# A change to a kernel

A Trainium2 kernel in raw Bass. Each change is traced through the code before it is run; then its result is given, and at the end why.

## The inputs

The reference program's inputs, by name, type and shape:

~~~text
x: float32 [625, 512]
src: int32 [20625]
dst: int32 [20625]
edge_attr_128: float32 [20625, 128]
L0_gnn_We1: float32 [128, 512]
L0_gnn_be1: float32 [512]
L0_gnn_We2: float32 [512, 512]
L0_gnn_be2: float32 [512]
L0_gnn_Wn1: float32 [512, 512]
L0_gnn_bn1: float32 [512]
L0_gnn_Wn2: float32 [512, 512]
L0_gnn_bn2: float32 [512]
L1_gnn_W_init: float32 [512, 512]
L1_gnn_W_fwd: float32 [3, 512, 512]
L1_gnn_W_bwd: float32 [3, 512, 512]
L1_gnn_W_self: float32 [3, 512, 1536]
L2_gnn_W: float32 [512, 512]
L2_gnn_b: float32 [512]
L3_gnn_W1: float32 [512, 256]
L3_gnn_b1: float32 [256]
L3_gnn_W2: float32 [256, 128]
L3_gnn_b2: float32 [128]
L3_gnn_W3: float32 [128, 128]
L3_gnn_b3: float32 [128]
L3_gnn_W4: float32 [512, 512]
L3_gnn_b4: float32 [512]
~~~

## The kernel

This version passes the check below. Parts that the changes do not touch are left out, as marked.

~~~python
from contextlib import ExitStack
import concourse.bass as bass
from concourse import mybir
F32 = mybir.dt.float32
F32R = mybir.dt.float32r
BF16 = mybir.dt.bfloat16
F16 = mybir.dt.float16
I32 = mybir.dt.int32
ALU = mybir.AluOpType
ACT = mybir.ActivationFunctionType
AX = mybir.AxisListType.X
P = 128
N = 625
C = 5
NC = N // C
NP = N + 1
HALF = (314, 312)
F = 512
K = F // P
E = 20625
R = 128
EP = 125
ET = E // EP
PAIR = 2 * P
STEPS = (E + C * (PAIR - 1)) // PAIR
TILES = 2 * STEPS
FOLDS = 6
PERM_FOLD = 9
PERM = PERM_FOLD * FOLDS
PERM_RING = 3
LIMB_BITS = P.bit_length() - 1
# ... lines 32 to 42 stand in the diff
    UNIT[_name], ACTS[_name] = _u, _a
    _u, _a = _u + _units, _a + _acts
LAYER_UNITS, LAYER_ACTS = 31, 26
NC_BYTES = C * F * 4
EPS = 1e-5
# ... lines 48 to 54 left out
class Step:
    def __init__(self, reg, c):
        self.reg, self.c = reg, c
    def at(self, k):
        return Step(self.reg, self.c + k)
    @property
    def slot(self):
        return self.c % 2
    def count(self, per, add=0):
        if self.reg is None:
            return per * self.c + add
        return self.reg * (2 * per) + (per * self.c + add)
# ... lines 67 to 70 left out
    def wait(self, eng, sem, per, add=0):
# ... lines 72 to 82 left out
def build(nc, a, out):
    with ExitStack() as ctx:
        def sem(name):
            return ctx.enter_context(nc.semaphore(name))
        base = (nc.sbuf_base + 63) // 64 * 64
        end = nc.sbuf_usable_end
        ctx.enter_context(nc.sbuf_tensor("arena", [P, end - base - 64], mybir.dt.uint8))
        size = {F32: 4, F32R: 4, I32: 4, BF16: 2, F16: 2}
        class Region:
            def __init__(self, at):
                self.at = at
            def __call__(self, name, shape, dt):
# ... lines 95 to 97 left out
                t = nc.alloc_sbuf_tensor_at(name, shape, dt, offset=self.at)
                self.at += (n + 31) // 32 * 32
                assert self.at <= end, (name, self.at, end)
                return t
        keep = Region(base)
        x_res = keep("x_res", [NC, C, F], F32)
# ... lines 104 to 110 left out
        stats = keep("stats", [NC, C, 6], F32)
# ... lines 112 to 120 left out
        w_hi = [keep(f"w_hi{i}", [P, K, F], F32R) for i in range(3)]
        w_raw = [Region(keep.at + i * K * F * 4)(f"w_raw{i}", [P, K, F], F32) for i in range(3)]
        w_lo = [keep(f"w_lo{i}", [P, K, F], F32R) for i in range(3)]
# ... lines 124 to 189 left out
        before = pre("before", [P, P], F32)
# ... lines 191 to 216 left out
        h_hi = node("h_hi", [NC, C, F], F32R)
        h_lo = node("h_lo", [NC, C, F], F32R)
        ht_hi = node("ht_hi", [P, K, NP], F32R)
        ht_lo = node("ht_lo", [P, K, NP], F32R)
# ... lines 221 to 233 left out
        ps = ctx.enter_context(nc.psum_tensor("ps", [P, 8, 512], F32))
# ... lines 235 to 237 left out
        x_in, edges_in, small_in, h_saved = sem("x_in"), sem("edges_in"), sem("small_in"), sem("h_saved")
        consts_ready = sem("consts_ready")
        ln_stats, ln_act, ln_coef = sem("ln_stats"), sem("ln_act"), sem("ln_coef")
# ... lines 241 to 260 left out
        filled, freed, act_done = sem("filled"), sem("freed"), sem("act_done")
# ... lines 262 to 264 left out
        rdeg_ready, scaled_x, rows_part = sem("rdeg_ready"), sem("scaled_x"), sem("rows_part")
        counts_ready, ranks_read = sem("counts_ready"), sem("ranks_read")
        z_lo_ready, split_g = sem("z_lo_ready"), sem("split_g")
# ... lines 268 to 272 left out
        def _(sp):
# ... lines 274 to 279 left out
            sp.dma_start(x_res[:], a["x"].rearrange("(c p) f -> p c f", p=NC)).then_inc(x_in, 16)
# ... lines 281 to 291 left out
            def load_factors(m):
                sp.wait_ge(split_lo, m * K)
                for part, w in enumerate((a["fold_a"], a["fold_b"])):
                    sp.dma_start(stage[:, part], w[bass.ds(m, 1)].rearrange("m p (k f) -> p (m k) f", k=K)).then_inc(stage_in, 16)
# ... lines 296 to 312 left out
            for j, source in enumerate(sources):
                if j == 0:
                    sp.wait_ge(filled, UNIT["aggT"] + 1)
# ... lines 316 to 321 left out
            sp.wait_ge(freed, UNIT["h1T"])
            sp.dma_start(row_b[:], a["b4"].to_broadcast([P, F])).then_inc(bias4_in, 16)
            out3 = out.rearrange("(c p) f -> c p f", p=NC)
            for c in range(C):
                sp.wait_ge(freed, UNIT["last"] + c + 1)
                sp.dma_start(out3[c], x_res[:, c]).then_inc(out_saved, 16)
            sp.wait_ge(out_saved, 16 * C)
        @block.gpsimd
        def _(pool):
# ... lines 331 to 344 left out
            pool.affine_select(out=ident[:], in_=ident[:], compare_op=ALU.not_equal, fill=1.0,
                               base=0, pattern=[[-1, P]], channel_multiplier=1).then_inc(consts_ready, 1)
            pool.affine_select(out=before[:], in_=ones32[:], compare_op=ALU.is_gt, fill=0.0,
# ... lines 348 to 358 left out
            def pick_edges(t):
                t.wait(pool, rT_mm, 1, -1)
                pool.tensor_copy(edge_picks[t.slot][:], table[:, bass.ds(t.count(2), 2), 0]).then_inc(picked, 1)
            def pick_nodes(t):
                t.wait(pool, msg_ready, 2, -2)
                pool.tensor_copy(node_picks[t.slot][:], table[:, bass.ds(t.count(2), 2), 2]).then_inc(picked, 1)
            def gather_edges(t):
                for j in range(2):
                    pool.indirect_dma_start(
                        rbf[t.slot][:, j], None, a["edge"],
                        bass.IndirectOffsetOnAxis(ap=edge_picks[t.slot][:, j:j + 1], axis=0)).then_inc(rbf_in[t.slot], 16)
            def gather_nodes(t):
                for j in range(2):
                    pool.indirect_dma_start(
                        xg[t.slot][:, j], None, h_dram,
                        bass.IndirectOffsetOnAxis(ap=node_picks[t.slot][:, j:j + 1], axis=0)).then_inc(xg_in[t.slot], 16)
            def silu_lo(t):
                s = t.slot
                pool.wait_ge(s_hi_ready, t.count(1, 1))
                t.wait(pool, feat_mm, 2, -2)
                pool.tensor_tensor(s_lo[s][:], s32[:], s_hi[s][:], op=ALU.subtract).then_inc(s_lo_ready, 1)
# ... lines 380 to 391 left out
            def edge_step(t):
                def within(k):
                    return t.reg is not None or t.c + k < STEPS
                if within(3):
                    pick_edges(t.at(3))
                if within(1):
                    pick_nodes(t.at(1))
                    pool.wait_ge(picked, t.count(2, 6) if within(3) else t.c + STEPS + 2)
                    silu_lo(t.at(1))
                if within(1):
                    gather_nodes(t.at(1))
                if within(3):
                    gather_edges(t.at(3))
            steps(pool, STEPS, edge_step)
            pool.wait_ge(flushed, 2 * STEPS)
            for m in (adj_hi[1], adj_lo[1], ht_hi, ht_lo):
                pool.memset(m[:, :, N:NP].bitcast(F32), 0.0).then_inc(pads_ready, 1)
            pool.wait_ge(small_in, 80)
            for c in range(C):
                pool.tensor_tensor(x_res[:, c], x_res[:, c], h32[:, c], op=ALU.add).then_inc(res_ready, 1)
            for c in range(C):
                pool.wait_ge(res_ready, c + 1)
# ... lines 414 to 421 stand in the diff
                pool.wait_ge(filled, UNIT["layer2"] + 16)
                for c in range(C):
                    d = slice(c * NC, c * NC + NC)
                    pool.tensor_tensor(diag[:, 0, c], adj_hi[0][:, c, d], adj_lo[0][:, c, d],
                                       op=ALU.add).then_inc(adj_self, 1)
# ... lines 427 to 434 left out
                for c in range(C):
                    d = slice(c * NC, c * NC + NC)
                    pool.tensor_tensor(adj_lo[0][:, c, d], diag[:, 1, c], adj_hi[0][:, c, d],
                                       op=ALU.subtract).then_inc(adj_self, 1)
            for j in range(3 * (LAYERS + 1)):
                if j == 3 * LAYERS:
# ... lines 441 to 443 left out
                pool.wait_ge(filled, free[j])
                pool.tensor_copy(w_hi[j % 3][:].rearrange("p k f -> p (k f)"), wstage[:]).then_inc(w_split, 1)
                pool.wait_ge(w_split, 2 * j + 1)
                pool.tensor_tensor(w_lo[j % 3][:].rearrange("p k f -> p (k f)"), wstage[:],
                                   w_hi[j % 3][:].rearrange("p k f -> p (k f)"), op=ALU.subtract).then_inc(w_split, 1)
        @block.scalar
        def _(act):
            act.wait_ge(consts_ready, 11)
            def norm(k):
                act.wait_ge(ln_stats, 2 * C * (k + 1))
                act.activation(std[:], mv[:, :, 1], ACT.Sqrt, bias=eps_col[0:NC, :]).then_inc(ln_act, 1)
                act.wait_ge(ln_coef, 2 * (k + 1))
                for c in range(C):
                    act.activation(h32[:, c], x_res[:, c], ACT.Relu, bias=shift[:, c:c + 1],
                                   scale=rstd[:, c:c + 1]).then_inc(ln_act, 1)
            def weights_high(start, end):
                for i in range(start, end):
# ... lines 461 to 464 left out
                    act.activation(WEIGHTS[i][0][:], WEIGHTS[i][2][:], ACT.Copy).then_inc(weights_hi, 1)
            def fold(m):
                act.wait_ge(stage_in, (m + 1) * 32)
                wait_rounds(act, fold_mm, m, K)
                for k in range(K):
                    act.activation(fold_hi[:, :, k], stage[:, :, k], ACT.Copy).then_inc(split_hi, 1)
                if isinstance(m, int):
                    weights_high(0, 2)
                    norm(0)
                    act.wait_ge(limbs_ready, 1)
                for u in range(K):
                    for i in range(PERM_UNIT[u], PERM_UNIT[u + 1]):
                        act.wait_ge(hots_made, (m * PERM_FOLD + i) * 3 + 2)
                        for part in (1, 2):
                            act.activation(marked[i % PERM_RING][:, part], hot_hi[i % PERM_RING][:], ACT.Copy,
                                           scale=limb[:, part, bass.ds(m * PERM_FOLD + i, 1)]).then_inc(marks_made, 1)
# ... lines 481 to 483 left out
                    act.activation(folded[:, u], ps[:, 1 + u], ACT.Copy).then_inc(fold_ev, 1)
# ... lines 485 to 487 left out
            def rows_hi(t):
                s = t.slot
                act.wait_ge(rT_mm, t.count(1, 1))
                t.wait(act, z1_mm, 2, -2)
                act.activation(rT_hi[s][:], ps[:, 0, 0:PAIR], ACT.Copy).then_inc(rT_hi_ready, 1)
            def silu(t):
                s = t.slot
                t.wait(act, s_lo_ready, 1)
                t.wait(act, s_hi_ready, 1)
                for u in range(K):
                    act.wait_ge(z1_mm, t.count(2, u // 2 + 1))
                    act.activation(s32[:, u], ps[:, 1 + u // 2, (u % 2) * PAIR:(u % 2) * PAIR + PAIR],
# ... lines 500 to 502 left out
                act.activation(s_hi[s][:], s32[:], ACT.Copy).then_inc(s_hi_ready, 1)
            def message_hi(t, j):
                s = t.slot
                act.wait_ge(msg_ready, t.count(2, j + 1))
                t.wait(act, scat_mm, 2, -2)
                act.activation(m_hi[s][:, j], msg[j][:], ACT.Copy).then_inc(m_hi_ready, 1)
# ... lines 509 to 513 left out
            def edge_step(t):
                if t.reg is not None or t.c + 1 < STEPS:
                    silu(t.at(1))
                if t.reg is not None or t.c + 2 < STEPS:
                    rows_hi(t.at(2))
# ... lines 519 to 521 left out
            def copy_units(stage_name, n, view, func=ACT.Copy):
                for i in range(n):
                    act.wait_ge(filled, UNIT[stage_name] + i + 1)
                    dst, src = view(i)
                    act.activation(dst, src, func).then_inc(act_done, 1)
            def bank(u):
                return ps[:, u % 8]
            def turned(stage_name):
                return lambda c: (ht_hi[:, :, c * NC:c * NC + NC],
                                  bank(UNIT[stage_name] + c)[:, 0:K * NC].rearrange("p (k n) -> p k n", k=K))
            act.wait_ge(flushed, 2 * STEPS)
            copy_units("aggT", C, turned("aggT"))
            for i in range(2 * K):
                u = UNIT["mlp1"] + i
                g, half, w = i // 2, i % 2, HALF[i % 2]
                cols = slice(half * HALF[0], half * HALF[0] + w)
                act.wait_ge(filled, u + 1)
                if i >= 2:
                    act.wait_ge(freed, u - 1)
                act.activation(z32[:, i % 2, 0:w], bank(u)[:, 0:w], ACT.Silu, bias=bn1[:, g:g + 1]).then_inc(act_done, 1)
                act.wait_ge(act_done, ACTS["mlp1"] + 2 * i + 1)
                act.activation(s1_hi[:, g, cols], z32[:, i % 2, 0:w], ACT.Copy).then_inc(act_done, 1)
            act.activation(adj_hi[0][:], acc3, ACT.Copy).then_inc(act_done, 1)
            def adjT_hi(i):
                j, part = i // 2, i % 2
                cols = slice(0, 4 * NC) if part == 0 else slice(4 * NC, N)
                w = 4 * NC if part == 0 else NC
                return adj_hi[1][:, j, cols], bank(UNIT["adjT"] + i)[0:NC, 0:w]
# ... lines 550 to 565 stand in the diff
                for i in range(16):
                    d, f, half, w = i // 8, i % 8 // 2, i % 2, HALF[i % 2]
                    cols = slice(half * HALF[0], half * HALF[0] + w)
                    act.wait_ge(freed, count(i + 1))
# ... lines 570 to 579 stand in the diff
            act.wait_ge(deg_step, 5)
            act.activation(root_col[:], deg_col[:], ACT.Sqrt).then_inc(deg_root, 1)
            norm(2)
            copy_units("h2T", C, turned("h2T"))
            for c in range(C):
                act.wait_ge(freed, UNIT["lin2"] + c + 1)
                act.activation(h_hi[:, c], g32[:, c], ACT.Copy, scale=dinv_col[:, 0, c:c + 1]).then_inc(act_done, 1)
            for half in range(2):
                act.wait_ge(freed, UNIT["sumrow"] + half + 1)
                cols = slice(half * HALF[0], half * HALF[0] + HALF[half])
                act.activation(root_row[:, cols], deg_row[:, cols], ACT.Sqrt).then_inc(act_done, 1)
            norm(3)
            copy_units("h3T", C, turned("h3T"))
            def conv(name, lin, f0, chunks):
                for c in range(C):
                    act.wait_ge(filled, UNIT[lin] + c + 1)
                    w = chunks * P
                    act.activation(h_hi[:, c, 0:w], bank(UNIT[lin] + c)[0:NC, 0:w], ACT.Copy,
                                   scale=dinv_col[:, 1, c:c + 1]).then_inc(act_done, 1)
                for i in range(2 * chunks):
# ... lines 600 to 605 left out
                    act.activation(relu32[:, i % 2, 0:w], z32[:, i % 2, 0:w], ACT.Relu,
                                   bias=conv_bias[:, f:f + 1]).then_inc(act_done, 1)
                    act.wait_ge(act_done, ACTS[name] + 2 * i + 1)
                    act.activation(ht_hi[:, f, cols], relu32[:, i % 2, 0:w], ACT.Copy).then_inc(act_done, 1)
            conv("conv_a", "lin_a", 0, 2)
            conv("conv_b", "lin_b", 2, 1)
            conv("conv_c", "lin_c", 3, 1)
        @block.tensor
        def _(pe):
            def three(outp, left, right, start, stop):
                (lh, ll), (rh, rl) = left, right
                pe.matmul(outp, lh, rh, start=start, stop=False)
                pe.matmul(outp, lh, rl, start=False, stop=False)
                return pe.matmul(outp, ll, rh, start=False, stop=stop)
            pe.wait_ge(consts_ready, 12)
            pe.wait_ge(counts_ready, 1)
            pe.matmul(ps[0:EP, 0, 0:C], before[0:EP, 0:EP], counts32[:], start=True, stop=True).then_inc(rank_mm, 1)
            pe.matmul(ps[0:EP, 1, 0:C], ones32[0:EP, 0:EP], counts32[:], start=True, stop=True).then_inc(rank_mm, 1)
            pe.wait_ge(ranks_read, 1)
            def fold(m):
                for u in range(K):
                    wait_rounds(pe, fold_ev, m, K, u + 1 - K)
                    for k in range(K):
# ... lines 629 to 632 left out
                        mm = three(ps[:, 1 + u], (fold_hi[:, 0, k, f], fold_lo[:, 0, k, f]),
                                   (fold_hi[:, 1, k], fold_lo[:, 1, k]), k == 0, k == K - 1)
                    mm.then_inc(fold_mm, 1)
                    for i in range(PERM_UNIT[u], PERM_UNIT[u + 1]):
                        pe.wait_ge(hots_made, (m * PERM_FOLD + i) * 3 + 3)
                        pe.wait_ge(marks_made, (m * PERM_FOLD + i) * 2 + 2)
                        pe.matmul(ps[:, 5, 0:3 * TILES], hot_lo[i % PERM_RING][:],
# ... lines 640 to 647 left out
            def turn_rows(t):
                s = t.slot
                pe.wait_ge(rbf_in[s], t.rounds(32))
                t.wait(pe, rT_lo_ready, 1)
                pe.transpose(ps[:, 0, 0:P], rbf[s][:, 0], ident[:])
                pe.transpose(ps[:, 0, P:PAIR], rbf[s][:, 1], ident[:]).then_inc(rT_mm, 1)
            def first_layer(t):
                s = t.slot
# ... lines 656 to 658 left out
                for u in range(K):
                    f = slice(u * P, u * P + P)
                    mm = three(ps[:, 1 + u // 2, (u % 2) * PAIR:(u % 2) * PAIR + PAIR],
                               (we1_hi[:, f], we1_lo[:, f]), (rT_hi[s][:], rT_lo[s][:]), True, True)
                    if u % 2:
                        mm.then_inc(z1_mm, 1)
            def second_layer(t, j):
                s = t.slot
# ... lines 667 to 670 left out
                for k in range(K):
                    mm = three(ps[:, 3 + j], (s_hi[s][:, k, e], s_lo[s][:, k, e]),
                               (we2_hi[:, k], we2_lo[:, k]), k == 0, k == K - 1)
                mm.then_inc(feat_mm, 1)
            def scatter(t):
                s = t.slot
# ... lines 677 to 680 left out
                for j in range(2):
                    pe.matmul(ps[0:NC, 5], oh_src[s][:, j, 0:NC], m_hi[s][:, j], start=j == 0, stop=False)
                    mm = pe.matmul(ps[0:NC, 5], oh_src[s][:, j, 0:NC], m_lo[s][:, j], start=False, stop=j == 1)
                mm.then_inc(scat_mm, 1)
                t.wait(pe, flushed, 2)
                for j in range(2):
                    pe.matmul(ps[0:NC, 6], oh_srcb[s][:, j, 0:NC], oh_dst[s][:, j, 0:512], start=j == 0, stop=j == 1)
                for j in range(2):
                    mm = pe.matmul(ps[0:NC, 7, 0:NP - 512], oh_srcb[s][:, j, 0:NC], oh_dst[s][:, j, 512:NP],
                                   start=j == 0, stop=j == 1)
                mm.then_inc(scat_mm, 1)
# ... lines 692 to 696 left out
            def edge_step(t):
                if t.reg is not None or t.c + 1 < STEPS:
                    first_layer(t.at(1))
                second_layer(t, 0)
                if t.reg is not None or t.c + 2 < STEPS:
                    turn_rows(t.at(2))
                second_layer(t, 1)
                if t.reg is not None or t.c > 0:
                    scatter(t.at(-1))
            steps(pe, STEPS, edge_step)
            scatter(Step(None, STEPS - 1))
            def unit(u):
                if u >= 8:
                    pe.wait_ge(freed, u - 7)
                return ps[:, u % 8]
            def turn(stage_name, src, ready, *need):
                for c in range(C):
                    pe.wait_ge(ready, need[0] + c if len(need) == 1 else need[0])
                    b = unit(UNIT[stage_name] + c)
                    for k in range(K):
                        mm = pe.transpose(b[:, k * NC:k * NC + NC], src(c, k), ident[0:NC, 0:NC])
                    mm.then_inc(filled, 1)
            def halves(i):
                w = HALF[i % 2]
                return slice((i % 2) * HALF[0], (i % 2) * HALF[0] + w), w
# ... lines 722 to 737 stand in the diff
            turn("aggT", lambda c, k: agg3[:, c, k * P:k * P + P], flushed, 2 * STEPS, 0)
            pe.wait_ge(pads_ready, 4)
            pe.wait_ge(act_done, ACTS["aggT"] + C)
            pe.wait_ge(freed, UNIT["aggT"] + C)
            for i in range(2 * K):
                g = slice(i // 2 * P, i // 2 * P + P)
                cols, w = halves(i)
                b = unit(UNIT["mlp1"] + i)
                for k in range(K):
# ... lines 747 to 755 stand in the diff
                    mm = three(b[0:NC], (s1_hi[:, k, n], s1_lo[:, k, n]), (w_hi[1][:, k], w_lo[1][:, k]),
                               k == 0, k == K - 1)
                mm.then_inc(filled, 1)
            for j in range(C):
                n = slice(j * NC, j * NC + NC)
                for part in range(2):
                    b = unit(UNIT["adjT"] + 2 * j + part)
                    for c in (range(4) if part == 0 else [4]):
                        at = c * NC if part == 0 else 0
# ... lines 765 to 784 stand in the diff
                    cols, w = halves(i)
                    b = unit(UNIT["degrow"] + 2 * d + i)
                    for c in range(C):
                        pe.matmul(b[:, 0:w], ones[0:NC, :], adj_hi[d][:, c, cols], start=c == 0, stop=False)
                        mm = pe.matmul(b[:, 0:w], ones[0:NC, :], adj_lo[d][:, c, cols], start=False, stop=c == C - 1)
                    mm.then_inc(filled, 1)
            def layer(l, last):
                def count(n):
                    return l * LAYER_UNITS + (UNIT["layer0"] + n)
# ... lines 794 to 800 stand in the diff
                    b = layer_unit(i)
                    fs = slice(f * P, f * P + P)
                    for c in range(C):
                        mm = three(b[:, 0:w], (h_hi[:, c, fs], h_lo[:, c, fs]),
# ... lines 805 to 812 stand in the diff
                            pe.wait_ge(z_lo_ready, l * 16 + 8 * m)
                        for k in range(K):
# ... lines 815 to 840 stand in the diff
            for i in range(2):
                cols, w = halves(i)
                b = unit(UNIT["sumrow"] + i)
                for c in range(C):
                    pe.matmul(b[:, 0:w], ones[0:NC, :], adj_hi[0][:, c, cols], start=c == 0, stop=False)
# ... lines 846 to 883 stand in the diff
                dve.wait_ge(ln_act, (1 + C) * k + 1)
                dve.reciprocal(rstd[:], std[:]).then_inc(ln_coef, 1)
                dve.wait_ge(ln_coef, 2 * k + 1)
                dve.scalar_tensor_tensor(out=shift[:], in0=mv[:, :, 0], scalar=-1.0, in1=rstd[:],
                                         op0=ALU.mult, op1=ALU.mult).then_inc(ln_coef, 1)
# ... lines 889 to 901 left out
            link(dve.tensor_tensor(member[:], reach[:, 0:C], reach[:, 1:C + 1], op=ALU.subtract))
# ... lines 903 to 907 left out
            link(dve.tensor_scalar(total_i[:], ps[0:EP, 1, 0:C], float(PAIR - 1), None, ALU.add))
# ... lines 909 to 912 left out
            link(dve.tensor_tensor(first[:], upto[:], chunks_f[:], op=ALU.subtract))
            link(dve.scalar_tensor_tensor(out=offset[:], in0=first[:], scalar=float(PAIR), in1=ps[0:EP, 0, 0:C],
# ... lines 915 to 946 left out
            def weights_low(start, end):
                for i in range(start, end):
                    high, low, raw = WEIGHTS[i]
                    dve.wait_ge(weights_hi, i + 1)
                    dve.tensor_tensor(low[:], raw[:], high[:], op=ALU.subtract).then_inc(weights_lo, 1)
            def fold(m):
                wait_rounds(dve, fold_mm, m, K)
                for k in range(K):
                    dve.wait_ge(split_hi, m * K + k + 1)
                    dve.tensor_tensor(fold_lo[:, :, k], stage[:, :, k], fold_hi[:, :, k],
                                      op=ALU.subtract).then_inc(split_lo, 1)
# ... lines 958 to 964 stand in the diff
                        dve.wait_ge(perm_mm, m * PERM_FOLD + (i - PERM_RING + 1))
                    dve.tensor_scalar(hot_lo[i % PERM_RING][:], iota_d[0:EP, 0:P], slot_lo[:, col], None,
                                      ALU.is_equal).then_inc(hots_made, 1)
                    dve.tensor_scalar(hot_hi[i % PERM_RING][:], iota_d[0:EP, 0:TILES], slot_hi[:, col], None,
# ... lines 969 to 978 left out
            perm3 = ps[:, 5, 0:3 * TILES].rearrange("p (b t) -> p b t", b=3)
# ... lines 980 to 988 left out
            for field, part in enumerate((perm_e[:], perm_i[:, 2], perm3[:, 2])):
                dve.tensor_tensor(table[:, :, field], table[:, :, field], part, op=ALU.add).then_inc(table_ready, 1)
# ... lines 991 to 997 left out
            def rows_lo(t):
                s = t.slot
                dve.wait_ge(rT_hi_ready, t.count(1, 1))
                dve.tensor_tensor(rT_lo[s][:], ps[:, 0, 0:PAIR], rT_hi[s][:], op=ALU.subtract).then_inc(rT_lo_ready, 1)
            def edge_feature(t, j):
                dve.wait_ge(feat_mm, t.count(2, j + 1))
                t.wait(dve, msg_ready, 2, j - 1)
                dve.tensor_tensor(feat[j][:], ps[:, 3 + j], row_a[:], op=ALU.add).then_inc(feat_ready, 1)
            def message(t, j):
                s = t.slot
# ... lines 1008 to 1011 left out
            def message_lo(t, j):
                s = t.slot
                dve.wait_ge(m_hi_ready, t.count(2, j + 1))
                dve.tensor_tensor(m_lo[s][:, j], msg[j][:], m_hi[s][:, j], op=ALU.subtract).then_inc(m_lo_ready, 1)
            def one_hots(t):
                s = t.slot
# ... lines 1018 to 1026 left out
            def flush(t):
# ... lines 1028 to 1032 left out
                dve.tensor_tensor(agg, ps[0:NC, 5], agg, op=ALU.add).then_inc(flushed, 1)
                dve.wait_ge(scat_mm, t.count(2, 2))
                t.wait(dve, flushed, 2)
                dve.tensor_tensor(adj, ps[0:NC, 6:8].rearrange("p b n -> p (b n)")[:, 0:NP], adj,
# ... lines 1037 to 1040 left out
            def edge_step(t):
# ... lines 1042 to 1044 left out
                if t.reg is not None or t.c + 2 < STEPS:
                    rows_lo(t.at(2))
# ... lines 1047 to 1049 left out
                if t.reg is not None or t.c > 0:
                    flush(t.at(-1))
# ... lines 1052 to 1057 left out
            def turned_lo(name):
                for c in range(C):
                    n = slice(c * NC, c * NC + NC)
                    dve.wait_ge(act_done, ACTS[name] + c + 1)
                    dve.tensor_tensor(ht_lo[:, :, n],
                                      bank(UNIT[name] + c)[:, 0:K * NC].rearrange("p (k n) -> p k n", k=K),
                                      ht_hi[:, :, n], op=ALU.subtract).then_inc(freed, 1)
            turned_lo("aggT")
            for i in range(2 * K):
                cols, w = halves(i)
                dve.wait_ge(act_done, ACTS["mlp1"] + 2 * i + 2)
                dve.tensor_tensor(s1_lo[:, i // 2, cols], z32[:, i % 2, 0:w], s1_hi[:, i // 2, cols],
                                  op=ALU.subtract).then_inc(freed, 1)
            for c in range(C):
# ... lines 1072 to 1078 stand in the diff
                dve.wait_ge(act_done, ACTS["adjT"] + 1 + i + 1)
# ... lines 1080 to 1099 stand in the diff
                    dve.wait_ge(filled, UNIT["degrow"] + 2 * d + i + 1)
                    dve.tensor_scalar(z32[:, i, 0:w], bank(UNIT["degrow"] + 2 * d + i)[:, 0:w], 1.0, None,
                                      ALU.max).then_inc(freed, 1)
                for i in range(2):
                    cols, w = halves(i)
                    dve.wait_ge(freed, UNIT["degrow"] + 2 * d + i + 1)
# ... lines 1106 to 1115 left out
            def layer(l, last):
                def count(n):
                    return l * LAYER_UNITS + (UNIT["layer0"] + n)
                def acts(n):
                    return l * LAYER_ACTS + (ACTS["layer0"] + n)
                def scale(i):
                    d = i // 8
                    cols, w = halves(i)
                    dve.wait_ge(filled, count(i + 1))
# ... lines 1125 to 1128 left out
                    dve.tensor_tensor(z32[:, i % 2, 0:w], ps[:, i % 8, 0:w], rdeg[d][:, cols], op=ALU.mult).then_inc(freed, 1)
                def low(i):
                    cols, w = halves(i)
                    d, f = i // 8, i % 8 // 2
                    dve.wait_ge(act_done, acts(i + 1))
                    dve.tensor_tensor(z_lo[d][:, f, cols], z32[:, i % 2, 0:w], z_hi[d][:, f, cols],
                                      op=ALU.subtract).then_inc(z_lo_ready, 1)
                scale(0)
                for i in range(1, 16):
                    scale(i)
                    low(i - 1)
                low(15)
                if last:
                    for c in range(C):
# ... lines 1143 to 1157 stand in the diff
                dve.wait_ge(filled, UNIT["lin2"] + c + 1)
                dve.tensor_tensor(g32[:, c], bank(UNIT["lin2"] + c)[0:NC], row_a[0:NC], op=ALU.add).then_inc(freed, 1)
            for c in range(C):
                dve.wait_ge(freed, UNIT["lin2"] + c + 1)
                dve.wait_ge(act_done, ACTS["lin2"] + c + 1)
                dve.scalar_tensor_tensor(out=h_lo[:, c], in0=g32[:, c], scalar=dinv_col[:, 0, c:c + 1],
                                         in1=h_hi[:, c], op0=ALU.mult, op1=ALU.subtract).then_inc(split_g, 1)
            for c in range(C):
                dve.wait_ge(filled, UNIT["conv2"] + c + 1)
# ... lines 1167 to 1180 stand in the diff
            dve.wait_ge(bias4_in, 16)
            dve.wait_ge(ln_act, 4 * (1 + C))
            for c in range(C):
                dve.tensor_tensor(x_res[:, c], x_res[:, c], row_b[0:NC], op=ALU.add).then_inc(scaled_x, 1)
            turned_lo("h3T")
            def conv(lin, name, f0, chunks):
                for c in range(C):
                    w = chunks * P
                    dve.wait_ge(act_done, ACTS[lin] + c + 1)
                    dve.scalar_tensor_tensor(out=h_lo[:, c, 0:w], in0=bank(UNIT[lin] + c)[0:NC, 0:w],
                                             scalar=dinv_col[:, 1, c:c + 1], in1=h_hi[:, c, 0:w],
                                             op0=ALU.mult, op1=ALU.subtract).then_inc(freed, 1)
                for i in range(2 * chunks):
                    cols, w = halves(i)
                    f = f0 + i // 2
                    dve.wait_ge(filled, UNIT[name] + i + 1)
                    if i >= 2:
                        dve.wait_ge(act_done, ACTS[name] + 2 * i - 3)
                    dve.tensor_tensor(z32[:, i % 2, 0:w], bank(UNIT[name] + i)[:, 0:w], dinv_row[:, cols],
                                      op=ALU.mult).then_inc(scaled, 1)
                    dve.wait_ge(act_done, ACTS[name] + 2 * i + 2)
                    dve.tensor_tensor(ht_lo[:, f, cols], relu32[:, i % 2, 0:w], ht_hi[:, f, cols],
                                      op=ALU.subtract).then_inc(freed, 1)
            conv("lin_a", "conv_a", 0, 2)
            conv("lin_b", "conv_b", 2, 1)
            conv("lin_c", "conv_c", 3, 1)
            dve.wait_ge(scaled_x, 2 * C)
            for c in range(C):
                dve.wait_ge(filled, UNIT["last"] + c + 1)
                dve.tensor_tensor(x_res[:, c], bank(UNIT["last"] + c)[0:NC], x_res[:, c], op=ALU.add).then_inc(freed, 1)
def kernel(**inputs):
# ... lines 1212 to 1219 left out
    for l in range(LAYERS):
        t = w_self[l].T
        selfw.append(packed(t[0:F]))
# ... lines 1223 to 1227 left out
    data = {
# ... lines 1229 to 1235 left out
        "lin2": packed(g["L2_gnn_W"].T), "b2": g["L2_gnn_b"].reshape(1, F),
# ... lines 1237 to 1249 left out
~~~

## The check

Each version is built for the chip and then run in the instruction-level simulator with its race detector on. The run must end, and the outputs must be finite and agree with the reference within bounds. A version can fail by a data race, a semaphore race, a deadlock, NaN or inf, wrong values, a read of memory that it has not written, or a refusal by the build. The simulator fills memory that was never written with NaN and refuses most reads of bytes that still belong to an earlier tile.

## Change 1, to the kernel above

~~~diff
--- before.py
+++ after.py
@@ -32,11 +32,23 @@
 LIMB_SHIFT, LIMB_MASK = 4, 15
 LAYERS = 3
 W1C, W2C, W3C = 256, 128, 128
-UNITS = [("aggT", 5, 5), ("mlp1", 8, 16), ("mlp2", 5, 0), ("adjT", 10, 11), ("h1T", 5, 5), ("init", 5, 5),
-         ("initT", 10, 5), ("degrow", 4, 0), ("layer0", 31, 26), ("layer1", 31, 26), ("layer2", 21, 16),
+UNITS = [("aggT", 5, 5), ("mlp1", 8, 16), ("mlp2", 5, 0), ("adjT", 10, 11), ("h1T", 5, 5), ("init", 15, 10),
+         ("degrow", 4, 0), ("layer0", 31, 26), ("layer1", 31, 26), ("layer2", 21, 16),
          ("h2T", 5, 5), ("lin2", 5, 5), ("conv2", 5, 0), ("sumrow", 2, 2), ("h3T", 5, 5), ("lin_a", 5, 5),
          ("conv_a", 4, 8), ("lin_b", 5, 5), ("conv_b", 2, 4), ("lin_c", 5, 5), ("conv_c", 2, 4), ("last", 5, 0)]
 PERM_UNIT = [PERM_FOLD * u // K for u in range(K + 1)]
+WOVEN, OUT_AT, TURN_AT = [], [0] * C, [0] * C
+_at = 0
+for _c in range(C + 1):
+    if _c < C:
+        WOVEN.append(("out", _c, _at))
+        OUT_AT[_c] = _at
+        _at += 1
+    if _c > 0:
+        WOVEN.append(("turn", _c - 1, _at))
+        TURN_AT[_c - 1] = _at
+        _at += 2
+OUT_END, WOVEN_UNITS = OUT_AT[C - 1] + 1, _at
 UNIT, ACTS = {}, {}
 _u = _a = 0
 for _name, _units, _acts in UNITS:
@@ -414,8 +426,8 @@
                 pool.tensor_tensor(x_res[:, c], x_res[:, c], row_b[0:NC], op=ALU.add).then_inc(res_ready, 1)
             pool.wait_ge(act_done, ACTS["adjT"] + 1)
             pool.tensor_tensor(adj_lo[0][:], acc3, adj_hi[0][:], op=ALU.subtract).then_inc(adj_split, 1)
-            layer_end = [UNIT[f"layer{l}"] + 16 + C for l in range(LAYERS)]
-            free = [UNIT["mlp1"] + 8, UNIT["mlp2"] + C, UNIT["init"] + C]
+            layer_end = [UNIT[f"layer{l}"] + 16 + (OUT_END if l < LAYERS - 1 else C) for l in range(LAYERS)]
+            free = [UNIT["mlp1"] + 8, UNIT["mlp2"] + C, UNIT["init"] + OUT_END]
             for l in range(LAYERS):
                 free += [layer_end[l]] * 3
             def add_loops():
@@ -550,16 +562,17 @@
             norm(1)
             copy_units("adjT", 2 * C, adjT_hi)
             copy_units("h1T", C, turned("h1T"))
-            def node_rows(unit):
-                return lambda c: (h_hi[:, c], bank(unit + c)[0:NC, :])
-            copy_units("init", C, node_rows(UNIT["init"]), ACT.Relu)
-            def turned_hi(unit, count):
-                for c in range(C):
-                    act.wait_ge(filled, count(2 * c + 1))
-                    act.activation(ht_hi[:, :, c * NC:c * NC + NC],
-                                   ps[:, (unit + 2 * c) % 8, 0:K * NC].rearrange("p (k n) -> p k n", k=K),
-                                   ACT.Copy).then_inc(act_done, 1)
-            turned_hi(UNIT["initT"], lambda n: UNIT["initT"] + n)
+            def out_and_turned(count, bank_of):
+                for what, c, at in WOVEN:
+                    act.wait_ge(filled, count(at + 1))
+                    b = bank_of(at)
+                    if what == "out":
+                        act.activation(h_hi[:, c], b[0:NC], ACT.Relu).then_inc(act_done, 1)
+                    else:
+                        act.activation(ht_hi[:, :, c * NC:c * NC + NC],
+                                       b[:, 0:K * NC].rearrange("p (k n) -> p k n", k=K),
+                                       ACT.Copy).then_inc(act_done, 1)
+            out_and_turned(lambda n: UNIT["init"] + n, lambda n: bank(UNIT["init"] + n))
             def layer(l, last):
                 def count(n):
                     return l * LAYER_UNITS + (UNIT["layer0"] + n)
@@ -570,10 +583,7 @@
                     act.activation(z_hi[d][:, f, cols], z32[:, i % 2, 0:w], ACT.Copy).then_inc(act_done, 1)
                 if last:
                     return
-                for c in range(C):
-                    act.wait_ge(filled, count(17 + c))
-                    act.activation(h_hi[:, c], ps[0:NC, (16 + c) % 8], ACT.Relu).then_inc(act_done, 1)
-                turned_hi(21, lambda n: count(21 + n))
+                out_and_turned(lambda n: count(16 + n), lambda n: ps[:, (16 + n) % 8])
             with act.Fori(0, LAYERS - 1) as l:
                 layer(l, False)
             layer(LAYERS - 1, True)
@@ -722,16 +732,20 @@
             def ht(k, c):
                 n = slice(c * NC, c * NC + NC)
                 return ht_hi[:, k, n], ht_lo[:, k, n]
-            def linear(stage_name, slot, width, at=0, ks=range(K)):
+            def linear(stage_name, slot, width, need, at=0, ks=range(K)):
                 ks = list(ks)
                 hi = w_hi[slot][:].rearrange("p k f -> p (k f)")
                 lo = w_lo[slot][:].rearrange("p k f -> p (k f)")
                 for c in range(C):
+                    pe.wait_ge(act_done, need(c)[0])
+                    pe.wait_ge(freed, need(c)[1])
                     b = unit(UNIT[stage_name] + c)
                     for n, k in enumerate(ks):
                         w = slice(at + n * width, at + n * width + width)
                         mm = three(b[0:NC, 0:width], ht(k, c), (hi[:, w], lo[:, w]), n == 0, n == len(ks) - 1)
                     mm.then_inc(filled, 1)
+            def after_turn(stage_name):
+                return lambda c: (ACTS[stage_name] + c + 1, UNIT[stage_name] + c + 1)
             pe.wait_ge(flushed, 2 * STEPS)
             pe.wait_ge(weights_hi, len(WEIGHTS))
             pe.wait_ge(weights_lo, len(WEIGHTS))
@@ -747,9 +761,10 @@
                     mm = three(b[:, 0:w], (w_hi[0][:, k, g], w_lo[0][:, k, g]),
                                (ht_hi[:, k, cols], ht_lo[:, k, cols]), k == 0, k == K - 1)
                 mm.then_inc(filled, 1)
-            pe.wait_ge(act_done, ACTS["mlp1"] + 4 * K)
-            pe.wait_ge(freed, UNIT["mlp1"] + 2 * K)
             for c in range(C):
+                last = 2 * K - 1 if c < 2 else 2 * K
+                pe.wait_ge(act_done, ACTS["mlp1"] + 2 * last)
+                pe.wait_ge(freed, UNIT["mlp1"] + last)
                 n = slice(c * NC, c * NC + NC)
                 b = unit(UNIT["mlp2"] + c)
                 for k in range(K):
@@ -765,20 +780,25 @@
                         mm = pe.transpose(b[0:NC, at:at + NC], acc3[:, c, n], ident[0:NC, 0:NC])
                     mm.then_inc(filled, 1)
             turn("h1T", lambda c, k: h32[:, c, k * P:k * P + P], ln_act, 2 * (1 + C) - C + 1)
-            pe.wait_ge(act_done, ACTS["h1T"] + C)
-            pe.wait_ge(freed, UNIT["h1T"] + C)
-            linear("init", 2, F)
-            def turn_split(count, unit_of):
-                for c in range(C):
+            def out_and_turn(count, unit_of, out_chunk):
+                for what, c, at in WOVEN:
+                    if what == "out":
+                        out_chunk(c, unit_of(at)).then_inc(filled, 1)
+                        continue
+                    pe.wait_ge(freed, count(OUT_AT[c] + 1))
                     for part, src in enumerate((h_hi, h_lo)):
-                        b = unit_of(2 * c + part)
+                        b = unit_of(at + part)
                         for k in range(K):
                             mm = pe.transpose(b[:, k * NC:k * NC + NC],
                                               src[:, c, k * P:k * P + P].bitcast(F32), ident[0:NC, 0:NC])
                         mm.then_inc(filled, 1)
-            pe.wait_ge(act_done, ACTS["init"] + C)
-            pe.wait_ge(freed, UNIT["init"] + C)
-            turn_split(None, lambda n: unit(UNIT["initT"] + n))
+            def init_chunk(c, b):
+                pe.wait_ge(act_done, ACTS["h1T"] + c + 1)
+                pe.wait_ge(freed, UNIT["h1T"] + c + 1)
+                for k in range(K):
+                    mm = three(b[0:NC], ht(k, c), (w_hi[2][:, k], w_lo[2][:, k]), k == 0, k == K - 1)
+                return mm
+            out_and_turn(lambda n: UNIT["init"] + n, lambda n: unit(UNIT["init"] + n), init_chunk)
             pe.wait_ge(adj_split, 1)
             for d in range(2):
                 for i in range(2):
@@ -794,7 +814,7 @@
                 def layer_unit(n):
                     pe.wait_ge(freed, count(n - 6 if n < 8 else n - 7))
                     return ps[:, n % 8]
-                pe.wait_ge(freed, count(0))
+                pe.wait_ge(freed, count(OUT_END - WOVEN_UNITS))
                 for i in range(16):
                     d, f = i // 8, i % 8 // 2
                     cols, w = halves(i)
@@ -805,8 +825,7 @@
                                    (adj_hi[d][:, c, cols], adj_lo[d][:, c, cols]), c == 0, c == C - 1)
                     mm.then_inc(filled, 1)
                 pe.wait_ge(w_split, (l + 1) * 6)
-                for c in range(C):
-                    b = layer_unit(16 + c)
+                def out_chunk(c, b):
                     n = slice(c * NC, c * NC + NC)
                     for m in range(3):
                         if c == 0 and m:
@@ -815,26 +834,28 @@
                             left = ht(k, c) if m == 0 else (z_hi[m - 1][:, k, n], z_lo[m - 1][:, k, n])
                             mm = three(b[0:NC], left, (w_hi[m][:, k], w_lo[m][:, k]),
                                        m == 0 and k == 0, m == 2 and k == K - 1)
-                    mm.then_inc(filled, 1)
-                if not last:
-                    pe.wait_ge(freed, count(16 + C))
-                    turn_split(None, lambda n: layer_unit(21 + n))
+                    return mm
+                if last:
+                    for c in range(C):
+                        out_chunk(c, layer_unit(16 + c)).then_inc(filled, 1)
+                else:
+                    out_and_turn(lambda n: count(16 + n), lambda n: layer_unit(16 + n), out_chunk)
+            pe.wait_ge(freed, UNIT["layer0"])
             with pe.Fori(0, LAYERS - 1) as l:
                 layer(l, False)
             layer(LAYERS - 1, True)
             pe.wait_ge(freed, UNIT["h2T"])
             turn("h2T", lambda c, k: h32[:, c, k * P:k * P + P], ln_act, 3 * (1 + C) - C + 1)
-            pe.wait_ge(act_done, ACTS["h2T"] + C)
-            pe.wait_ge(freed, UNIT["h2T"] + C)
             pe.wait_ge(w_split, 2 * 3 * LAYERS + 2)
-            linear("lin2", 0, F)
-            pe.wait_ge(act_done, ACTS["lin2"] + C)
-            pe.wait_ge(split_g, C)
+            linear("lin2", 0, F, after_turn("h2T"))
             pe.wait_ge(adj_self, 3 * C + 1)
             for c in range(C):
                 n = slice(c * NC, c * NC + NC)
                 b = unit(UNIT["conv2"] + c)
                 for q in range(C):
+                    if c == 0:
+                        pe.wait_ge(act_done, ACTS["lin2"] + q + 1)
+                        pe.wait_ge(split_g, q + 1)
                     mm = three(b[0:NC], (adj_hi[0][:, q, n], adj_lo[0][:, q, n]), (h_hi[:, q], h_lo[:, q]),
                                q == 0, q == C - 1)
                 mm.then_inc(filled, 1)
@@ -846,38 +867,36 @@
                     mm = pe.matmul(b[:, 0:w], ones[0:NC, :], adj_lo[0][:, c, cols], start=False, stop=c == C - 1)
                 mm.then_inc(filled, 1)
             turn("h3T", lambda c, k: h32[:, c, k * P:k * P + P], ln_act, 4 * (1 + C) - C + 1)
-            pe.wait_ge(act_done, ACTS["h3T"] + C)
-            pe.wait_ge(freed, UNIT["h3T"] + C)
             pe.wait_ge(w_split, 2 * 3 * LAYERS + 4)
             def conv(lin, name, f0, chunks):
-                pe.wait_ge(act_done, ACTS[lin] + C)
-                pe.wait_ge(freed, UNIT[lin] + C)
                 for i in range(2 * chunks):
                     fs = slice(i // 2 * P, i // 2 * P + P)
                     cols, w = halves(i)
                     b = unit(UNIT[name] + i)
                     for c in range(C):
+                        if i == 0:
+                            pe.wait_ge(act_done, ACTS[lin] + c + 1)
+                            pe.wait_ge(freed, UNIT[lin] + c + 1)
                         mm = three(b[:, 0:w], (h_hi[:, c, fs], h_lo[:, c, fs]),
                                    (adj_hi[0][:, c, cols], adj_lo[0][:, c, cols]), c == 0, c == C - 1)
                     mm.then_inc(filled, 1)
-                pe.wait_ge(act_done, ACTS[name] + 4 * chunks)
-                pe.wait_ge(freed, UNIT[name] + 2 * chunks)
-            linear("lin_a", 1, W1C)
+            def after_conv(name, chunks):
+                return lambda c: (ACTS[name] + 2 * (2 * chunks - (c < 2)), UNIT[name] + 2 * chunks - (c < 2))
+            linear("lin_a", 1, W1C, after_turn("h3T"))
             conv("lin_a", "conv_a", 0, 2)
-            linear("lin_b", 1, W2C, at=K * W1C, ks=(0, 1))
+            linear("lin_b", 1, W2C, after_conv("conv_a", 2), at=K * W1C, ks=(0, 1))
             conv("lin_b", "conv_b", 2, 1)
-            linear("lin_c", 1, W3C, at=K * W1C + 2 * W2C, ks=(2,))
+            linear("lin_c", 1, W3C, after_conv("conv_b", 1), at=K * W1C + 2 * W2C, ks=(2,))
             conv("lin_c", "conv_c", 3, 1)
             pe.wait_ge(w_split, 2 * 3 * (LAYERS + 1))
-            linear("last", 2, F)
+            linear("last", 2, F, after_conv("conv_c", 1))
         @block.vector
         def _(dve):
             def bank(u):
                 return ps[:, u % 8]
-            def norm(k, ready, need):
-                for c in range(C):
-                    dve.wait_ge(ready, need)
-                    dve.bn_stats(stats[:, c], x_res[:, c]).then_inc(ln_stats, 1)
+            def row_stats(c):
+                dve.bn_stats(stats[:, c], x_res[:, c]).then_inc(ln_stats, 1)
+            def norm(k):
                 dve.wait_ge(ln_stats, 2 * C * k + C)
                 for c in range(C):
                     dve.bn_aggr(mv[:, c], stats[:, c]).then_inc(ln_stats, 1)
@@ -958,7 +977,10 @@
                 if isinstance(m, int):
                     limbs()
                     weights_low(0, 2)
-                    norm(0, x_in, 16)
+                    dve.wait_ge(x_in, 16)
+                    for c in range(C):
+                        row_stats(c)
+                    norm(0)
                 for i in range(PERM_FOLD):
                     col = bass.ds(m * PERM_FOLD + i, 1)
                     if not isinstance(m, int) or m > 0 or i >= PERM_RING:
@@ -1072,7 +1094,9 @@
                 dve.wait_ge(filled, UNIT["mlp2"] + c + 1)
                 dve.wait_ge(res_ready, 2 * C)
                 dve.tensor_tensor(x_res[:, c], bank(UNIT["mlp2"] + c)[0:NC], x_res[:, c], op=ALU.add).then_inc(freed, 1)
-            norm(1, freed, UNIT["mlp2"] + C)
+                dve.wait_ge(freed, UNIT["mlp2"] + c + 1)
+                row_stats(c)
+            norm(1)
             for i in range(2 * C):
                 cols = slice(0, 4 * NC) if i % 2 == 0 else slice(4 * NC, N)
                 w = 4 * NC if i % 2 == 0 else NC
@@ -1080,20 +1104,18 @@
                 dve.tensor_tensor(adj_lo[1][:, i // 2, cols], bank(UNIT["adjT"] + i)[0:NC, 0:w],
                                   adj_hi[1][:, i // 2, cols], op=ALU.subtract).then_inc(freed, 1)
             turned_lo("h1T")
-            def rows_relu_lo(count, bank_of, acts):
-                for c in range(C):
-                    dve.wait_ge(act_done, acts(c + 1))
-                    dve.scalar_tensor_tensor(out=h_lo[:, c], in0=bank_of(c)[0:NC], scalar=0.0, in1=h_hi[:, c],
-                                             op0=ALU.max, op1=ALU.subtract).then_inc(freed, 1)
-            def turned_pairs(bank_of, fill, acts):
-                for c in range(C):
-                    dve.wait_ge(filled, fill(2 * c + 2))
-                    dve.wait_ge(act_done, acts(c + 1))
-                    dve.tensor_copy(ht_lo[:, :, c * NC:c * NC + NC],
-                                    bank_of(2 * c + 1)[:, 0:K * NC].rearrange("p (k n) -> p k n", k=K)).then_inc(freed, 2)
-            rows_relu_lo(None, lambda c: bank(UNIT["init"] + c), lambda n: ACTS["init"] + n)
-            turned_pairs(lambda n: bank(UNIT["initT"] + n), lambda n: UNIT["initT"] + n,
-                         lambda n: ACTS["initT"] + n)
+            def out_and_turned(count, bank_of, acts):
+                for i, (what, c, at) in enumerate(WOVEN):
+                    if what == "out":
+                        dve.wait_ge(act_done, acts(i + 1))
+                        dve.scalar_tensor_tensor(out=h_lo[:, c], in0=bank_of(at)[0:NC], scalar=0.0, in1=h_hi[:, c],
+                                                 op0=ALU.max, op1=ALU.subtract).then_inc(freed, 1)
+                    else:
+                        dve.wait_ge(filled, count(at + 2))
+                        dve.wait_ge(act_done, acts(i + 1))
+                        dve.tensor_copy(ht_lo[:, :, c * NC:c * NC + NC],
+                                        bank_of(at + 1)[:, 0:K * NC].rearrange("p (k n) -> p k n", k=K)).then_inc(freed, 2)
+            out_and_turned(lambda n: UNIT["init"] + n, lambda n: bank(UNIT["init"] + n), lambda n: ACTS["init"] + n)
             for d in range(2):
                 for i in range(2):
                     cols, w = halves(i)
@@ -1143,15 +1165,16 @@
                         dve.wait_ge(filled, count(17 + c))
                         dve.scalar_tensor_tensor(out=x_res[:, c], in0=ps[0:NC, (16 + c) % 8], scalar=0.0,
                                                  in1=x_res[:, c], op0=ALU.max, op1=ALU.add).then_inc(freed, 1)
+                        dve.wait_ge(freed, count(17 + c))
+                        row_stats(c)
                     return
-                rows_relu_lo(None, lambda c: ps[:, (16 + c) % 8], lambda n: acts(16 + n))
-                turned_pairs(lambda n: ps[:, (21 + n) % 8], lambda n: count(21 + n), lambda n: acts(21 + n))
+                out_and_turned(lambda n: count(16 + n), lambda n: ps[:, (16 + n) % 8], lambda n: acts(16 + n))
             with dve.Fori(0, LAYERS - 1) as l:
                 layer(l, False)
             layer(LAYERS - 1, True)
+            norm(2)
             dve.wait_ge(deg_root, 1)
             dve.reciprocal(dinv_col[:], root_col[:]).then_inc(deg_step, 1)
-            norm(2, freed, UNIT["h2T"])
             turned_lo("h2T")
             dve.wait_ge(bias2_in, 16)
             for c in range(C):
@@ -1167,14 +1190,15 @@
                 dve.wait_ge(split_g, C)
                 dve.tensor_scalar(g32[:, c], bank(UNIT["conv2"] + c)[0:NC], dinv_col[:, 0, c:c + 1], 0.0,
                                   ALU.mult, ALU.max).then_inc(freed, 1)
-            for c in range(C):
                 dve.wait_ge(freed, UNIT["conv2"] + c + 1)
                 dve.tensor_tensor(x_res[:, c], x_res[:, c], g32[:, c], op=ALU.add).then_inc(scaled_x, 1)
+                dve.wait_ge(scaled_x, c + 1)
+                row_stats(c)
             for i in range(2):
                 cols, w = halves(i)
                 dve.wait_ge(filled, UNIT["sumrow"] + i + 1)
                 dve.tensor_scalar(deg_row[:, cols], bank(UNIT["sumrow"] + i)[:, 0:w], 1.0, None, ALU.max).then_inc(freed, 1)
-            norm(3, scaled_x, C)
+            norm(3)
             dve.wait_ge(act_done, ACTS["sumrow"] + 2)
             dve.reciprocal(dinv_row[:], root_row[:]).then_inc(rdeg_ready, 1)
             dve.wait_ge(rdeg_ready, 5)
~~~

### Trace

1. Hunks in order.
- Constants: "init" becomes 15 units and 10 acts, "initT" goes; WOVEN, OUT_AT, OUT_END and WOVEN_UNITS are new.
- Pool: `layer_end` and `free` use OUT_END (waits on `filled`, buffers w_hi/w_lo).
- Scalar: one `out_and_turned` replaces the two loops (h_hi, ht_hi, banks, `act_done`) in init and in layers.
- Tensor: `linear` takes per-chunk waits; mlp2 waits per chunk; init and layers weave out and turn units; layer start waits `count(OUT_END - WOVEN_UNITS)`; conv2, conv and h2T/h3T waits become per-chunk.
- Vector: `row_stats` is split from `norm` and interleaved; h_lo and ht_lo work is woven; norm(2) moves above the dinv_col reciprocal.

2. Unit table. Running the loop: out0 at 0, out1 at 1, turn0 at 2-3, out2 at 4, turn1 at 5-6, out3 at 7, turn2 at 8-9, out4 at 10, turn3 at 11-12, turn4 at 13-14. WOVEN_UNITS = 15, OUT_END = 11, and there are 10 entries, one act each. 5+10 = 15 units and 5+5 = 10 acts, so later bases hold: init 33, degrow 48, layer0 52, layer1 83, layer2 114, h2T 135. A layer is 16+15 = 31 units and 16+10 = 26 acts, equal to LAYER_UNITS and LAYER_ACTS.

3. Do the three engines agree on index and bank? In a layer PE takes `layer_unit(16 + at)`, bank (16+at)%8. Scalar waits `count(16 + at + 1)` and reads `ps[:, (16 + n) % 8]`. Vector waits `acts(16 + i + 1)` and, for a turn, `count(16 + at + 2)`. For turn0, units 18 and 19 sit in banks 2 and 3; Scalar reads bank 2 after `filled` 19, and Vector reads bank 3 after `filled` 20 and act 19 (i=2), then adds 2 to `freed`. Freed totals follow unit order: 17, 18, 20, 21, 23, and finally 31. The sets match.

4. Can a bank be rewritten early at a layer boundary? For n<8 the wait is `count(n - 6)`. Bank 0 was last used by unit 24 of the previous layer, needing freed 25 = count(-6). Bank 6 was unit 30, needing count(0), which n=6 waits for. Bank 7 was unit 23, covered. For n≥8, `count(n - 7)` covers unit n-8. Layer 0 follows differently numbered units: degrow unit 48 is bank 0 and needs 49, while count(-6) is only 46. The added `pe.wait_ge(freed, UNIT["layer0"])`, value 52, closes that before the loop. After layer 2, `pe.wait_ge(freed, UNIT["h2T"])` still stands.

5. Does a new layer read h_hi/h_lo before they are complete? count(-4) is 27 freed units of the previous layer, one past out4 at 16+10. That increment comes from the h_lo write, which itself waits for Scalar's h_hi. All five chunks are ready; turns 3 and 4 may remain pending, yet they touch only ht.

6. Are those pending ht chunks needed by a later `out_chunk`? `layer_unit(16)` waits count(9), increments made by `scale` after Vector has run the preceding turns, and each ht_lo copy waited for its `act_done`. That orders ht.

7. Does weaving overwrite something still being read? turn c writes ht chunk c only after `filled` of a transpose that PE issued after out c and out c+1; the Trainium skill (TensorE) states MATMULs start and complete in program order. Later out chunks read other columns. h_hi[c] is overwritten by out c once all sixteen aggregation units have finished. In init, `turned_lo("h1T")` reads ht_hi before `freed` reaches the value turn0 demands, so that read precedes Scalar's rewrite. w_hi[2] is replaced at filled init+11, after out4's matmuls; layers use 16+11 likewise, and the last layer 16+5.

8. Could the weave deadlock? PE issues out0, out1, then waits freed for out0; Scalar and Vector need only out0's fill for it. The turn1 trip waits freed 5 (out2), already issued. The last unit, 30, waits count(23), i.e. turn1's second unit. Every wait points backward in the common order, so no cycle arises.

9. Partial waits by columns. For mlp2, c<2 covers nodes 0-249, below 314, so i=0..6 suffices: acts 14, freed 7. Chunk 2 covers 250-374 and waits for 8. For `after_conv("conv_a", 2)`, c<2 waits acts 6, freed 3, through i=2 (f=1, half 0). conv_b and conv_c give acts 2, freed 1. Concurrent writes fall in columns 314 onward, disjoint from the reads. lin_b chunk 4 is unit 170, bank 2, held by 162; `unit` waits freed 163.

10. Does dropping the trailing waits expose h_hi to a rewrite? Scalar writes lin_b's h_hi after `filled` lin_b, which follows conv_a on PE. conv's i=0 pass waits every `ACTS[lin] + c + 1` and freed value before reading that chunk, so later passes are covered. conv2's c=0 pass does the same with `split_g`, and Vector overwrites g32 only after that fill and `split_g` C. No gap remains.

11. Statistics. Each `row_stats` follows a self-wait: freed mlp2+c+1, count(17+c), or scaled_x c+1. `ln_stats` reaches 5, 15, 25, 35 before each norm's bn_aggr. The Trainium skill (VectorE) warns that a same-engine read-after-write needs a semaphore; these waits supply it. In norm(1), x_res was added after `res_ready` 2C. The stats rewrite follows earlier aggregations through the ln_stats/ln_act/ln_coef chain.

12. Does moving norm(2) above the dinv_col reciprocal form a cycle? Scalar runs `deg_step` 5, root sqrt, then norm(2); Vector's norm(2) waits ln_act 13. The five deg_step increments stand in unprinted lines, but the reciprocal that moves waits for `deg_root`, which itself needs those five, so it cannot be among them. norm(3) stays after sumrow, whose freed values Scalar needs first. dinv_col is read after lin2 frees, issued behind the reciprocal on Vector, whose queue the Trainium skill calls strict FIFO.

13. Weighing: the woven operands keep their former engines and shapes, and no unordered access or wait cycle was found. The riskiest new access is a layer's matmul reading h_hi/h_lo while the previous turns are pending; `pe.wait_ge(freed, count(OUT_END - WOVEN_UNITS))` closes it. The forecast is a pass, with residual doubt over unprinted lines.

Verdict before the run: it passes the check (chance of passing: 87 in 100).

### Result

The version passed the check.

## Why change 1 passed

A near version failed with a data race:

~~~text
PsumBankConflict: PSUM bank conflict (core 0): PE WRITE(ps) and the earlier DVE READ(ps) both use PSUM bank 0, partitions 0-31, and nothing orders them: the earlier instruction is DVE instruction #1589 and engine PE is only synchronized with DVE instructions through #1588.
Prior Instruction I-5619 : DVE TensorScalarPtr wait:S[filled]>=49 out=[dt.float32@z32_182_set:[[628, 128], [1, 314]]] in=[dt.float32@ps_set:[[4096, 128], [1, 314]], 1] op0=AluOpType.max reverse0=False op1=AluOpType.bypass reverse1=False apply_transpose=False is_tensor_scalar_addr=False is_scalar_tensor_tensor=False is_tensor_tensor_scan=False negate_second_output=False  update:S[freed]++1
[cut]
~~~

From that version to this one:

~~~diff
--- before.py
+++ after.py
@@ -841,4 +841,5 @@
                 else:
                     out_and_turn(lambda n: count(16 + n), lambda n: layer_unit(16 + n), out_chunk)
+            pe.wait_ge(freed, UNIT["layer0"])
             with pe.Fori(0, LAYERS - 1) as l:
                 layer(l, False)
~~~

The weakest place is layer 0's entry. The loop's start wait `pe.wait_ge(freed, count(OUT_END - WOVEN_UNITS))` is count(11 - 15) = count(-4). Between two woven layers that suits 31 units, since `layer_unit` covers each bank. Before layer 0, however, stand the four degrow units, 48 to 51, in banks 0 to 3.

With `UNIT["layer0"]` = 52, count(-4) is 48, and `layer_unit(0)` adds only count(-6) = 46. Freeing degrow unit 48, in bank 0, needs `freed` 49. The added `pe.wait_ge(freed, UNIT["layer0"])` asks for 52, so all four have been read before `ps[:, 0]` is written.

The near version lacks that line alone. Its message names a PE write against a DVE `TensorScalarPtr` with `S[filled]>=49` and `op0=AluOpType.max`: the degrow read of unit 48. PE was synchronized through #1588, one instruction short of #1589, which fits `freed` 48. The rule comes from the message; the Trainium skill's PSUM page likewise forbids a TensorE write and a VectorE read of one bank and quadrant at once. The near version on a chip was not run.

The trace in hindsight. The forecast was right. Step 4 decided it: unit 48 in bank 0 needs 49, and the line added before the loop asks 52. It named count(-6) = 46 and left out the start wait of 48, which is also short.

Step 7, "after out c and out c+1", fails for c = 4: there is no out5, and turn4 follows out4.
Step 8, "turn1 trip waits freed 5 (out2)", is false: OUT_AT[1] = 1, so it waits for count(2), out1; turn2 waits for 5.
Step 11, "Each `row_stats` follows a self-wait", is false for norm(0), which follows `dve.wait_ge(x_in, 16)`, a DMA semaphore.

Step 12 relied on unprinted `deg_step` lines; the pass settles its deadlock doubt in the simulator only.

To carry over. When a loop's start wait is loosened to suit its own previous trip, recount it for the first trip, against the units that really precede the loop and the banks they hold.
